# A change to a kernel

A Trainium2 kernel in raw Bass. Each change is traced through the code before it is run; then its result is given, and at the end why.

## The inputs

The reference program's inputs, by name, type and shape:

~~~text
x: float32 [4, 1024, 256]
ctx_1024: float32 [4, 77, 256]
fside_BxS_0: float32 [4, 1024]
mask_BxS2_bk0: bool [4, 77]
L0_xattn_ln_gamma: float32 [256]
L0_xattn_null_kv: float32 [2, 64]
L0_xattn_Wq: float32 [256, 512]
L0_xattn_Wkv: float32 [256, 1024]
L0_xattn_Wo: float32 [512, 256]
L0_xattn_out_gamma: float32 [256]
L0_xattn_w_gate: float32 [256, 8]
L0_xattn_w1: float32 [8, 256, 1024]
L0_xattn_w2: float32 [8, 1024, 256]
L0_ffn_gate_w: float32 [8, 256]
L0_ffn_W1: float32 [8, 256, 1024]
L0_ffn_b1: float32 [8, 1024]
L0_ffn_W2: float32 [8, 1024, 256]
L0_ffn_b2: float32 [8, 256]
L0_ffn_sW1: float32 [256, 1024]
L0_ffn_sb1: float32 [1024]
L0_ffn_sW2: float32 [1024, 256]
L0_ffn_sb2: float32 [256]
~~~

## The kernel

This version passes the check below. Parts that the changes do not touch are left out, as marked.

~~~python
from contextlib import ExitStack
# ... lines 2 to 7 stand in the diff
ACT = mybir.ActivationFunctionType
AX = mybir.AxisListType
ds = bass.ds
P = 128
B, N, D = 4, 1024, 256
KC = D // P
NCTX = 77
NK = NCTX + 1
H, DH = 8, 64
NQ = H * DH // P
SK = H * NK
PK = 640
PC = PK // P
E = 8
F = 1024
FC = F // P
CAP = 2 * N // E
THRESH = 0.2
T = B * N
NT = T // P
NP_ = NT // 2
TPB = N // P
R = 2 * P
RW = 272
CID = D + E
S1 = E * B * CAP
G1 = S1 // R
GS = T // R
G2 = (2 * T + E * (R - 1)) // R
S2 = G2 * R
SPARE = 2 * P
# ... lines 39 to 42 left out
def build(nc, io):
    with ExitStack() as ctx:
        def sb(name, shape, dt=F32):
            return ctx.enter_context(nc.sbuf_tensor(name, shape, dt))
        def sem(name):
            return ctx.enter_context(nc.semaphore(name))
        bank = [ctx.enter_context(nc.psum_tensor(f"bank{i}", [P, 512], F32)) for i in range(8)]
# ... lines 50 to 113 stand in the diff
        RB = sb("RB", [P, NT, E])
        rows6 = RB[:, :, 0:6]
        RT = sb("RT", [P, NT, E])
        OH = sb("OH", [P, 2, NT, E])
        TO = sb("TO", [P, 2, E, NT])
# ... lines 119 to 125 stand in the diff
        OHT = sb("OHT", [P, G2, E])
        oht2 = SCN[:].rearrange("p k e j -> p (k e j)")[:, 0:G2 * E].rearrange("p (t e) -> p t e", e=E)
# ... lines 128 to 139 stand in the diff
        (text_ready, textT_ps, textT_ready, att_ps, z_ready, rstd_ready, tanh_ready, a_ready,
         aT_ps, aT_ready, gate_ps, gate_ready) = (sem(n) for n in (
             "text_ready", "textT_ps", "textT_ready", "att_ps", "z_ready", "rstd_ready", "tanh_ready", "a_ready",
             "aT_ps", "aT_ready", "gate_ps", "gate_ready"))
        text_kept = [sem(f"text_kept{i}") for i in range(2)]
        a_kept = [sem(f"a_kept{i}") for i in range(2)]
        (score_ps, score_ready, max_ready, sub_ready, exp_ready, rec_ready, prob_ready, probT_ps,
         probT_ready) = (sem(n) for n in (
             "score_ps", "score_ready", "max_ready", "sub_ready", "exp_ready", "rec_ready", "prob_ready",
             "probT_ps", "probT_ready"))
        dve_self = sem("dve_self")
        rt_sub, rt_exp, rt_hot, rt_pos, rt_done = (sem(n) for n in ("rt_sub", "rt_exp", "rt_hot", "rt_pos", "rt_done"))
# ... lines 152 to 163 stand in the diff
        NPAR = 14
        NCONST = 12
        M2 = G1 + GS
        block = ctx.enter_context(nc.Block())
        def rows(dram, g, width=D):
            return dram[ds(g * R, R), 0:width].rearrange("(h p) d -> p h d", p=P)
        def run_steps(eng, step, lo, first, last, hi, chain=None, per=0):
            for s in range(lo, first):
                step(s, s % 2)
            with eng.Fori(first // 2, last // 2) as i:
                if chain:
                    chain.enter((i - first // 2) * per)
                step(2 * i, 0)
                step(2 * i + 1, 1)
                if chain:
                    chain.leave((last - first) // 2, per)
            for s in range(last, hi):
                step(s, s % 2)
# ... lines 182 to 187 left out
            def link(self, ins, scratch=None):
                ins.then_inc(self.own, 1)
                self.n += 1
                if scratch:
                    wait_apart(self.eng, scratch, self.own, self.base + self.n)
                else:
                    self.eng.wait_ge(self.own, self.base + self.n)
# ... lines 195 to 199 left out
        def known(s, least):
            return not isinstance(s, int) or s >= least
        def below(s, end):
            return not isinstance(s, int) or s < end
        @block.sync
        def _(sp):
# ... lines 206 to 215 left out
            for b in range(B):
                sp.dma_start(X[:, b * TPB:(b + 1) * TPB, :],
                             io["x"][b * N:(b + 1) * N, :].rearrange("(t p) d -> p t d", p=P)).then_inc(x_in, 16)
# ... lines 219 to 224 left out
            def copy_step(s, par):
                if below(s, NP_):
                    sp.wait_ge(text_ready, s + 1)
                    sp.dma_start(AR[:, ds(2 * s, 2), 0:D], text[par][:]).then_inc(text_kept[par], 16)
                if known(s, 3):
                    sp.wait_ge(a_ready, s - 2)
# ... lines 231 to 267 stand in the diff
                sp.dma_start(AR[:, ds(2 * s, 2), 0:D], text[par][:]).then_inc(xn_out[par], 16)
            run_steps(sp, xn_step, 0, 0, NP_, NP_)
# ... lines 270 to 307 stand in the diff
            sp.wait_ge(filled, 16 * 6)
        @block.tensor
        def _(pe):
            mm = nc.tensor.matmul
# ... lines 312 to 407 left out
            def count_slots(n, w, banks):
                pe.wait_ge(rt_hot, n)
                mm(banks[0], upper[:], OH[:, 0:w, :, :].rearrange("p k j e -> p (k j e)"), start=True, stop=True)
                mm(banks[1], ones[:], OH[:, 0:w, :, :].rearrange("p k j e -> p (k j e)"), start=True,
                   stop=True).then_inc(rt_pos, 1)
            count_slots(1, 2, (bank[5][:], bank[6][:]))
# ... lines 414 to 464 stand in the diff
                    if known(s, 1):
                        pe.wait_ge(cT_ready, s)
                    transposes(bank[0] if par == 0 else bank[6], text[par], cT_ps)
                if known(s, 1):
                    pe.wait_ge(cT_ready, s)
                    if known(s, 2):
                        pe.wait_ge(cg_ready, s - 1)
                    for u in range(2):
                        for k in range(KC):
                            last = mm(bank[7][:, u * E:(u + 1) * E], xnT[1 - par][:, u, k, :], wg2[:, k, :],
                                      start=(k == 0), stop=(k == KC - 1))
                    last.then_inc(cg_ps, 1)
            run_steps(pe, x2_step, 0, 2, NP_, NP_ + 1)
# ... lines 478 to 504 stand in the diff
            act.wait_ge(consts, NCONST)
            for dram, n in ((xs1, G1), (xs2, G2)):
                for h in range(2):
                    act.dma_start(dram[0:n * R, :].rearrange("(n h p) c -> h p n c", h=2, p=P)[h],
                                  fill[:, h, :].unsqueeze(1).broadcast_to([P, n, RW])).then_inc(filled, 16)
            act.dma_start(acc1[T:T + SPARE, :].rearrange("(h p) d -> p h d", p=P), fill[:, :, 0:D]).then_inc(filled, 16)
            act.dma_start(out[T:T + SPARE, :].rearrange("(h p) d -> p h d", p=P), fill[:, :, 0:D]).then_inc(filled, 16)
# ... lines 512 to 526 left out
            def att_step(s, par):
# ... lines 528 to 547 left out
                if below(s, NP_ - 1):
                    act.wait_ge(textT_ps, s + 2)
                    A_(tT[:].rearrange("p u k n -> p (u k n)"), bank[0][:], ACT.Copy).then_inc(textT_ready, 1)
                if C:
# ... lines 552 to 554 left out
                    A_(aT[:].rearrange("p u k n -> p (u k n)"), bank[6][:], ACT.Copy).then_inc(aT_ready, 1)
            run_steps(act, att_step, -1, 6, 14, NP_ + 3)
            def route_exp(n):
# ... lines 558 to 586 stand in the diff
            def x2_logits(s):
                act.wait_ge(cg_ps, s + 1)
                A_(LG[:, ds(2 * s, 2), :], bank[7][:, 0:2 * E].rearrange("p (u e) -> p u e", u=2), ACT.Copy).then_inc(cg_ready, 1)
            def x2_step(s, par):
                act.wait_ge(cT_ps, s + 1)
                A_(xnT[par][:].rearrange("p u k n -> p (u k n)"), bank[0 if par == 0 else 6][:], ACT.Copy).then_inc(cT_ready, 1)
                if known(s, 1):
                    x2_logits(s - 1)
            x2_tanh(0)
            for b in range(B):
                if b < B - 1:
                    x2_tanh(b + 1)
                first = b * TPB // 2
# ... lines 600 to 615 stand in the diff
            ve = nc.vector
            chain = Chain(v, dve_self)
# ... lines 618 to 628 left out
            def row_stats(t, n):
# ... lines 630 to 632 left out
                link(ve.tensor_tensor(t_b, m_e, m_o, ALU.add))
                link(ve.tensor_scalar(mean, t_b, 0.5, None, ALU.mult))
# ... lines 635 to 644 stand in the diff
            ve.tensor_scalar(maskb[:, :, 1:NK], mask8[:].rearrange("p (b n) -> p b n", b=B), FMAX, -FMAX, ALU.mult,
                             ALU.add).then_inc(maskb_ready, 1)
# ... lines 647 to 677 left out
            def att_step(s, par):
# ... lines 679 to 723 left out
                if C:
# ... lines 725 to 728 left out
                    ve.tensor_copy(nwt[:], rstd[:]).then_inc(rstd_ready, 1)
                if A:
                    mask_and_max(1)
                if L:
                    if known(s, 1):
# ... lines 734 to 740 stand in the diff
                    ve.tensor_copy(LG[:, ds(2 * s - 8, 2), :], bank[7][:, 0:2 * E].rearrange("p (u e) -> p u e", u=2))\
# ... lines 742 to 754 left out
            def softmax(n):
                link(ve.tensor_reduce(mx, LG[:], AX.X, ALU.max))
                ve.tensor_tensor(RA[:], LG[:], bc(mx), ALU.subtract).then_inc(rt_sub, 1)
# ... lines 758 to 814 left out
            def scale_out(g, par, free, metas, w):
                v.wait_ge(y_ps, g + 1)
# ... lines 817 to 820 left out
                last.then_inc(y_ready, 1)
            def moe1_out(g, k, e):
                par = k % 2
                def free():
# ... lines 825 to 859 stand in the diff
            combine_weights()
            link(ve.tensor_copy(POS[:, 1], hot1))
            ve.tensor_tensor(OH[:, 0], OH[:, 0], OH[:, 1], ALU.add).then_inc(rt_hot, 1)
# ... lines 863 to 873 stand in the diff
            link(ve.tensor_copy(tot, bank[7][:, NT * E:2 * NT * E].rearrange("p (j e) -> p e j", e=E)))
            link(ve.memset(TO[:, 1], 1.0))
            link(ve.memset(TO[:, 1, :, 0:1], 0.0))
            link(ve.tensor_tensor_scan(SCN[:, 0].rearrange("p e j -> p (e j)"), TO[:, 1].rearrange("p e j -> p (e j)"),
                                       tot.rearrange("p e j -> p (e j)"), 0.0, ALU.mult, ALU.add))
            count, tiles, end, start, off = (e8[:, i, :] for i in range(5))
# ... lines 880 to 885 stand in the diff
            link(ve.tensor_tensor_scan(end, ones[:, 0:E], tiles, 0.0, ALU.mult, ALU.add))
            link(ve.tensor_tensor(start, end, tiles, ALU.subtract))
            link(ve.tensor_scalar(off, start, float(R), None, ALU.mult))
            link(ve.tensor_tensor(POS[:, 0], POS[:, 0], te(off), ALU.add))
            pick(p1, hot1, POS[:, 0])
# ... lines 891 to 896 stand in the diff
            link(ve.tensor_tensor(OHT[:], OHT[:], oht2, ALU.mult))
# ... lines 898 to 913 stand in the diff
                    v.wait_ge(shared_out[par], 16 * GS // 2)
# ... lines 915 to 921 stand in the diff
            tiles_done = pool.alloc_register("tiles_done")
            po.memset(area[:, 0:2496], 0.0).then_inc(kb_zero, 1)
            po.memset(area[:, 2496:6592], 0.0).then_inc(kb_zero, 1)
# ... lines 925 to 930 left out
            def iota(dst, pattern, base=0, mult=0, wait=False):
                const(po.iota(dst, pattern, base=base, channel_multiplier=mult, allow_small_or_imprecise_dtypes=True), wait)
# ... lines 933 to 978 left out
            def scatter_add(dram, par, done):
                for u in range(2):
                    po.indirect_dma_start(dram, bass.IndirectOffsetOnAxis(ap=meta[par][:, u, E:E + 1].bitcast(I32), axis=0),
                                          y[par][:, u, :], None, compute_op=ALU.add).then_inc(done, 16)
            for i in range(2):
                pool.wait_ge(a_kept[i], 32 * NP_ // 2)
# ... lines 985 to 987 left out
            pool.wait_ge(rows_out, 16 * 2 * NT)
# ... lines 989 to 991 left out
            def tile_step(n, dram, sums, first, done):
                def step(t, par):
# ... lines 994 to 997 left out
                    if known(t, 1):
                        pool.reg_mov(tiles_done, first + t)
                        pool.wait_ge(rt_done, 1)
                        pool.wait_ge(y_ready, tiles_done)
                        scatter_add(sums, 1 - par, done)
# ... lines 1003 to 1015 stand in the diff
            for i in range(2):
                pool.wait_ge(shared_out[i], 16 * GS // 2)
            run_steps(pool, tile_step(G2, xs2, out, M2, added2), 0, 2, G2 - G2 % 2, G2 + 1)
def kernel(x, ctx_1024, fside_BxS_0, mask_BxS2_bk0, L0_xattn_ln_gamma, L0_xattn_null_kv, L0_xattn_Wq, L0_xattn_Wkv,
# ... lines 1020 to 1052 left out
    arrays, io = {}, {}
    for name, v in data.items():
        v = np.ascontiguousarray(v)
        arrays[f"in_{name}"] = v
        io[name] = nc.dram_tensor(f"in_{name}", v.shape, mybir.dt.from_np(v.dtype), kind="ExternalInput").ap()
    io["out"] = nc.dram_tensor("out_rows", (T + SPARE, D), F32, kind="ExternalOutput").ap()
# ... lines 1059 to 1061 left out
~~~

## The check

Each version is built for the chip and then run in the instruction-level simulator with its race detector on. The run must end, and the outputs must be finite and agree with the reference within bounds. A version can fail by a data race, a semaphore race, a deadlock, NaN or inf, wrong values, a read of memory that it has not written, or a refusal by the build. The simulator fills memory that was never written with NaN and refuses most reads of bytes that still belong to an earlier tile.

## Change 1, to the kernel above

~~~diff
--- before.py
+++ after.py
@@ -2,6 +2,7 @@
 import concourse.bass as bass
 from concourse import mybir
 F32 = mybir.dt.float32
+F32R = mybir.dt.float32r
 I32 = mybir.dt.int32
 U8 = mybir.dt.uint8
 ALU = mybir.AluOpType
@@ -50,64 +51,28 @@
         xs1 = nc.dram_tensor("xs1", [S1ROWS, RW], F32).ap()
         xs2 = nc.dram_tensor("xs2", [S2, RW], F32).ap()
         xn2 = nc.dram_tensor("xn2", [T, D], F32).ap()
+        x2b = nc.dram_tensor("x2b", [T, D], F32).ap()
         acc1 = nc.dram_tensor("acc1", [T + SPARE, D], F32).ap()
         out = io["out"]
-        X = sb("X", [P, NT, D])
         AR = sb("AR", [P, NT, RW])
         ident = sb("ident", [P, P])
         upper = sb("upper", [P, P])
         ones = sb("ones", [P, P])
         iota_e8 = sb("iota_e8", [P, E])
-        first_slot = sb("first_slot", [P, B, E])
-        spare_row = sb("spare_row", [P, 2, NT])
         iota_256k = sb("iota_256k", [P, NT // 2])
         iota_t = sb("iota_t", [P, G2])
         iota_e = sb("iota_e", [P, E])
-        seg1 = sb("seg1", [P, 2 * E * NT])
-        fill = sb("fill", [P, 2, RW])
-        nullc = sb("nullc", [P, 2])
-        gcol = sb("gcol", [P, KC])
-        ogam = sb("ogam", [P, D])
         sb2 = sb("sb2", [P, D])
-        mask8 = sb("mask8", [P, B * NCTX], U8)
-        maskb = sb("maskb", [P, B, NK])
         sb1 = sb("sb1", [P, FC])
-        prob = sb("prob", [P, NT])
-        wg1 = sb("wg1", [P, KC, E])
         wg2 = sb("wg2", [P, KC, E])
-        area = sb("area", [P, 12288])
-        KB = area[:, 0:2496].rearrange("p (b q c) -> p b q c", b=B, q=NQ)
-        VB = area[:, 2496:6592].rearrange("p (b q c) -> p b q c", b=B, q=NQ)
-        MQ = area[:, 6592:11584].rearrange("p (b k c) -> p b k c", b=B, k=KC)
-        w1b = [area[:, 4096 * i:4096 * i + 2048].rearrange("p (k f) -> p k f", k=KC) for i in range(2)]
-        w2b = [area[:, 4096 * i + 2048:4096 * i + 4096].rearrange("p (c d) -> p c d", c=FC) for i in range(2)]
-        area2 = sb("area2", [P, 5120])
-        VW = area2[:, :].rearrange("p (b c d) -> p b c d", b=B, c=PC)
-        hT = [area2[:, 2048 * i:2048 * i + 2048].rearrange("p (c r) -> p c r", c=FC) for i in range(2)]
-        xT = [area2[:, 4096 + 512 * i:4608 + 512 * i].rearrange("p (k r) -> p k r", k=KC) for i in range(2)]
-        area3 = sb("area3", [P, 4712])
-        wkv = area3[:, 0:2048].rearrange("p (k n) -> p k n", k=KC)
-        wqT = area3[:, 2048:3072].rearrange("p (q n) -> p q n", q=NQ)
-        wo = area3[:, 3072:4096].rearrange("p (q n) -> p q n", q=NQ)
-        ctxT = area3[:, 4096:4712].rearrange("p (k n) -> p k n", k=KC)
-        score = [[area3[:, PK * (2 * i + u):PK * (2 * i + u + 1)] for u in range(2)] for i in range(2)]
-        pT = [area3[:, PK * (4 + u):PK * (5 + u)].rearrange("p (c n) -> p c n", c=PC) for u in range(2)]
         b1b = [sb(f"b1b{i}", [P, FC]) for i in range(2)]
         b2b = [sb(f"b2b{i}", [P, D]) for i in range(2)]
         text = [sb(f"text{i}", [P, 2, D]) for i in range(2)]
-        tT = sb("tT", [P, 2, KC, P])
-        z = [sb(f"z{i}", [P, 2, D]) for i in range(2)]
-        act_a = [sb(f"act_a{i}", [P, 2, D]) for i in range(2)]
-        aT = sb("aT", [P, 2, KC, P])
-        xnT = [aT, tT]
-        smax = [[sb(f"smax{i}{u}", [P, H]) for u in range(2)] for i in range(2)]
-        ssum = [sb(f"ssum{u}", [P, H]) for u in range(2)]
-        srec = [sb(f"srec{u}", [P, H]) for u in range(2)]
-        st6 = sb("st6", [P, 2, 6])
-        mv_out = sb("mv_out", [P, 2, 2])
-        var = sb("var", [P, 2])
-        rstd = sb("rstd", [P, 2])
-        nwt = sb("nwt", [P, 2])
+        xr = text
+        y = [sb(f"y{i}", [P, 2, D]) for i in range(2)]
+        meta = [sb(f"meta{i}", [P, 2, E + 1]) for i in range(2)]
+        wsel = sb("wsel", [P, 2, E])
+        wv = sb("wv", [P, 2])
         ln = sb("ln", [P, 7, NT])
         LG = sb("LG", [P, NT, E])
         RA = sb("RA", [P, NT, E])
@@ -119,7 +84,6 @@
         SCN = sb("SCN", [P, 2, E, NT])
         POS = sb("POS", [P, 2, NT, E])
         v32 = sb("v32", [P, 16, NT])
-        m1c = sb("m1c", [P, B, E])
         slot = [sb(f"slot{k}", [P, NT], I32) for k in range(2)]
         cmp = TO[:].rearrange("p k e j -> p (k e j)")[:, 0:E * NT // 2].rearrange("p (e n) -> p e n", e=E)
         e8 = sb("e8", [P, 5, E])
@@ -128,12 +92,58 @@
         eidf = sb("eidf", [P, G2])
         eid = sb("eid", [P, G2], I32)
         cell_v = sb("cell_v", [P, 2])
-        xr = text
-        meta = [sb(f"meta{i}", [P, 2, E + 1]) for i in range(2)]
-        y = [sb(f"y{i}", [P, 2, D]) for i in range(2)]
-        yb = z[0]
-        wsel = sb("wsel", [P, 2, E])
-        wv = sb("wv", [P, 2])
+        with ExitStack() as first:
+            def sa(name, shape, dt=F32):
+                return first.enter_context(nc.sbuf_tensor(name, shape, dt))
+            X = sa("X", [P, NT, D])
+            area = sa("area", [P, 12288])
+            KB = area[:, 0:2496].rearrange("p (b q c) -> p b q c", b=B, q=NQ)
+            VB = area[:, 2496:6592].rearrange("p (b q c) -> p b q c", b=B, q=NQ)
+            MQ = area[:, 6592:11584].rearrange("p (b k c) -> p b k c", b=B, k=KC)
+            VW = sa("VW", [P, B, PC, D])
+            area3 = sa("area3", [P, 4712])
+            wkv = area3[:, 0:2048].rearrange("p (k n) -> p k n", k=KC)
+            wqT = area3[:, 2048:3072].rearrange("p (q n) -> p q n", q=NQ)
+            wo = area3[:, 3072:4096].rearrange("p (q n) -> p q n", q=NQ)
+            ctxT = area3[:, 4096:4712].rearrange("p (k n) -> p k n", k=KC)
+            score = [[area3[:, PK * (2 * i + u):PK * (2 * i + u + 1)] for u in range(2)] for i in range(2)]
+            pT = [area3[:, PK * (4 + u):PK * (5 + u)].rearrange("p (c n) -> p c n", c=PC) for u in range(2)]
+            z = [sa(f"z{i}", [P, 2, D]) for i in range(2)]
+            act_a = [sa(f"act_a{i}", [P, 2, D]) for i in range(2)]
+            tT = sa("tT", [P, 2, KC, P])
+            aT = sa("aT", [P, 2, KC, P])
+            smax = [[sa(f"smax{i}{u}", [P, H]) for u in range(2)] for i in range(2)]
+            ssum = [sa(f"ssum{u}", [P, H]) for u in range(2)]
+            srec = [sa(f"srec{u}", [P, H]) for u in range(2)]
+            st6 = sa("st6", [P, 2, 6])
+            mv_out = sa("mv_out", [P, 2, 2])
+            var = sa("var", [P, 2])
+            rstd = sa("rstd", [P, 2])
+            nwt = sa("nwt", [P, 2])
+            first_slot = sa("first_slot", [P, B, E])
+            spare_row = sa("spare_row", [P, 2, NT])
+            seg1 = sa("seg1", [P, 2 * E * NT])
+            m1c = sa("m1c", [P, B, E])
+            fill = sa("fill", [P, 2, RW])
+            nullc = sa("nullc", [P, 2])
+            gcol = sa("gcol", [P, KC])
+            ogam = sa("ogam", [P, D])
+            mask8 = sa("mask8", [P, B * NCTX], U8)
+            maskb = sa("maskb", [P, B, NK])
+            prob = sa("prob", [P, NT])
+            wg1 = sa("wg1", [P, KC, E])
+        raw = sb("raw", [P, 4, F])
+        w_h = [sb(f"w_h{i}", [P, 4, F], F32R) for i in range(2)]
+        w_l = [sb(f"w_l{i}", [P, 4, F], F32R) for i in range(2)]
+        h_h = [sb(f"h_h{i}", [P, FC, R], F32R) for i in range(2)]
+        h_l = [sb(f"h_l{i}", [P, FC, R], F32R) for i in range(2)]
+        x_h = [sb(f"x_h{i}", [P, KC, R], F32R) for i in range(2)]
+        x_l = [sb(f"x_l{i}", [P, KC, R], F32R) for i in range(2)]
+        gel = sb("gel", [P, FC // 2, 2 * R])
+        x2 = [raw[:, 2 * i:2 * i + 2, :].rearrange("p q f -> p (q f)").rearrange("p (t d) -> p t d", t=TPB)
+              for i in range(2)]
+        xnT = [gel[:, i, :].rearrange("p (u k n) -> p u k n", u=2, k=KC) for i in range(2)]
+        yb = sb("yb", [P, 2, D])
         x_in, par_in, filled, consts, kb_zero = sem("x_in"), sem("par_in"), sem("filled"), sem("consts"), sem("kb_zero")
         kv_ps, k_ev, v_ev, m_ps, m_ev, vw_ps, vw_ev, maskb_ready = (sem(n) for n in (
             "kv_ps", "k_ev", "v_ev", "m_ps", "m_ev", "vw_ps", "vw_ev", "maskb_ready"))
@@ -152,12 +162,17 @@
         rows_out, rows_out2 = sem("rows_out"), sem("rows_out2")
         x_rows = [sem(f"x_rows{i}") for i in range(2)]
         meta_in = [sem(f"meta_in{i}") for i in range(2)]
-        w1_in = [sem(f"w1_in{i}") for i in range(2)]
-        w2_in = [sem(f"w2_in{i}") for i in range(2)]
+        b1_in = [sem(f"b1_in{i}") for i in range(2)]
+        b2_in = [sem(f"b2_in{i}") for i in range(2)]
+        w1_in, w2_in, w_high, w_low, x_low, h_low, gelu_done = (sem(n) for n in (
+            "w1_in", "w2_in", "w_high", "w_low", "x_low", "h_low", "gelu_done"))
         shared_out = [sem(f"shared_out{i}") for i in range(2)]
         xT_ps, xT_ready, h_ps, h_ready, y_ps, y_ready, added1, added2 = (sem(n) for n in (
             "xT_ps", "xT_ready", "h_ps", "h_ready", "y_ps", "y_ready", "added1", "added2"))
         acc_in = [sem(f"acc_in{b}") for b in range(B)]
+        x2_in = [sem(f"x2_in{b}") for b in range(B)]
+        x2_kept = [sem(f"x2_kept{b}") for b in range(B)]
+        y_in = [sem(f"y_in{i}") for i in range(2)]
         xn_out = [sem(f"xn_out{i}") for i in range(2)]
         c_tanh, c_norm, c_bias, cT_ps, cT_ready, cg_ps, cg_ready = (sem(n) for n in (
             "c_tanh", "c_norm", "c_bias", "cT_ps", "cT_ready", "cg_ps", "cg_ready"))
@@ -231,37 +246,40 @@
                     sp.dma_start(AR[:, ds(2 * s - 6, 2), 0:D], act_a[1 - par][:]).then_inc(a_kept[1 - par], 16)
                     sp.dma_start(rows(acc1, s - 3), act_a[1 - par][:]).then_inc(a_kept[1 - par], 16)
             run_steps(sp, copy_step, 0, 4, NP_, NP_ + 3)
-            def w1_load(e, name, wb):
-                sp.dma_start(w1b[wb], io[name][ds(e, 1), :, :].rearrange("o p (k f) -> p (o k) f", k=KC)).then_inc(w1_in[wb], 16)
-            def w2_load(e, name, wb):
-                sp.dma_start(w2b[wb], io[name][ds(e, 1), :, :].rearrange("o p (c d) -> p (o c) d", c=FC)).then_inc(w2_in[wb], 16)
+            def w1_load(n, e, name):
+                if known(n, 1):
+                    sp.wait_ge(w_low, 4 * n - 2)
+                sp.dma_start(raw[:, 0:2, :], io[name][ds(e, 1), :, :].rearrange("o p (k f) -> p (o k) f", k=KC)).then_inc(w1_in, 16)
+            def w2_load(n, e, name):
+                if known(n, 1):
+                    sp.wait_ge(w_low, 4 * n)
+                sp.dma_start(raw[:, 2:4, :], io[name][ds(e, 1), :, :].rearrange("o p (h f) -> p (o h) f", h=2)).then_inc(w2_in, 16)
             sp.wait_ge(att_ps, NP_)
-            for e in range(2):
-                w1_load(e, "W1a", e)
-                w2_load(e, "W2a", e)
+            w1_load(0, 0, "W1a")
+            w2_load(0, 0, "W2a")
             sp.wait_ge(rows_out, 16 * 2 * NT)
             def x_load(g, par, src):
                 if known(g, 2):
                     sp.wait_ge(xT_ps, g - 1)
                 sp.dma_start(xr[par][:], src).then_inc(x_rows[par], 16)
-            for g in range(8):
-                x_load(g, g % 2, rows(xs1, g))
-            with sp.Fori(1, E // 2) as i:
-                for h in range(2):
-                    sp.wait_ge(h_ps, 4 * (8 * i - 4 + 4 * h))
-                    w1_load(2 * i + h, "W1a", h)
-                    sp.wait_ge(y_ps, 8 * i - 4 + 4 * h)
-                    w2_load(2 * i + h, "W2a", h)
-                    for k in range(4):
-                        x_load(8 * i + 4 * h + k, k % 2, rows(xs1, 8 * i + 4 * h + k))
-            sp.wait_ge(h_ps, 4 * (G1 - 4))
-            w1_load(0, "sW1", 0)
-            sp.wait_ge(y_ps, G1 - 4)
-            w2_load(0, "sW2", 0)
+            def moe1_loads(e, following, names):
+                for k in range(4):
+                    g = 4 * e + k
+                    x_load(g, k % 2, rows(xs1, g))
+                    if k == 1:
+                        w1_load(e + 1, following, names[0])
+                w2_load(e + 1, following, names[1])
+            moe1_loads(0, 1, ("W1a", "W2a"))
+            with sp.Fori(1, E - 1) as e:
+                moe1_loads(e, e + 1, ("W1a", "W2a"))
+            moe1_loads(E - 1, 0, ("sW1", "sW2"))
             sp.wait_ge(added1, 32 * G1)
+            sp.wait_ge(w_low, 4 * E + 4)
             for b in range(B):
                 sp.dma_start(AR[:, b * TPB:(b + 1) * TPB, 0:D],
                              acc1[b * N:(b + 1) * N, :].rearrange("(t p) d -> p t d", p=P)).then_inc(acc_in[b], 16)
+                if b < 2:
+                    sp.dma_start(x2[b], io["x"][b * N:(b + 1) * N, :].rearrange("(t p) d -> p t d", p=P)).then_inc(x2_in[b], 16)
             def xn_step(s, par):
                 sp.wait_ge(c_norm, s + 1)
                 sp.dma_start(rows(xn2, s), text[par][:]).then_inc(xn_out[par], 16)
@@ -270,38 +288,42 @@
             for i in range(2):
                 sp.wait_ge(xn_out[i], 32 * NP_ // 2)
             sp.wait_ge(cT_ps, NP_)
+            for b in range(B):
+                sp.wait_ge(x2_kept[b], 16)
             for t in range(2):
                 x_load(G1 + t, t, rows(xn2, t))
+                sp.dma_start(y[t][:], rows(x2b, t)).then_inc(y_in[t], 16)
             def shared_store(t, par):
                 sp.wait_ge(y_ready, G1 + t + 1)
                 sp.dma_start(rows(out, t), y[par][:]).then_inc(shared_out[par], 16)
             def shared_step(t, par):
                 x_load(G1 + t + 2, par, rows(xn2, t + 2))
                 shared_store(t, par)
+                sp.wait_ge(shared_out[par], 16 * (t // 2 + 1))
+                sp.dma_start(y[par][:], rows(x2b, t + 2)).then_inc(y_in[par], 16)
             run_steps(sp, shared_step, 0, 0, GS - 2, GS - 2)
             sp.wait_ge(rt_done, 2)
             sp.wait_ge(rows_out2, 16 * 2 * NT)
-            def routed_w(t, wb):
+            def routed_w(t, par):
                 e = sp.value_load(eid[0:1, ds(t, 1)], min_val=0, max_val=E - 1)
-                last = G1 if not known(t, 1) else M2 + t - 1
-                sp.wait_ge(h_ps, 4 * last)
-                w1_load(e, "W1b", wb)
-                sp.wait_ge(h_ready, 4 * last)
-                sp.dma_start(b1b[wb][:], io["b1"][ds(e, 1), :, :].rearrange("o p c -> p (o c)")).then_inc(w1_in[wb], 16)
-                sp.wait_ge(y_ps, last)
-                w2_load(e, "W2b", wb)
-                sp.wait_ge(y_ready, last)
-                sp.dma_start(b2b[wb][:], io["b2"][ds(e, 1), :].broadcast_to([P, D])).then_inc(w2_in[wb], 16)
-            routed_w(0, 1)
+                g, n = M2 + t, E + 1 + t
+                w1_load(n, e, "W1b")
+                if known(t, 2):
+                    sp.wait_ge(h_ready, 4 * g - 4)
+                sp.dma_start(b1b[par][:], io["b1"][ds(e, 1), :, :].rearrange("o p c -> p (o c)")).then_inc(b1_in[par], 16)
+                w2_load(n, e, "W2b")
+                if known(t, 2):
+                    sp.wait_ge(y_ready, g - 1)
+                sp.dma_start(b2b[par][:], io["b2"][ds(e, 1), :].broadcast_to([P, D])).then_inc(b2_in[par], 16)
             for t in (GS - 2, GS - 1):
                 x_load(G1 + t + 2, t % 2, rows(xs2, t + 2 - GS))
                 shared_store(t, t % 2)
+            routed_w(0, 0)
             def routed_step(t, par):
-                x_load(M2 + t + 2, par, rows(xs2, t + 2))
-                routed_w(t + 1, par)
-            last = G2 - 2 - G2 % 2
-            run_steps(sp, routed_step, 0, 2, last, G2 - 2)
-            routed_w(G2 - 1, (G2 - 2) % 2)
+                if below(t, G2 - 2):
+                    x_load(M2 + t + 2, par, rows(xs2, t + 2))
+                routed_w(t + 1, 1 - par)
+            run_steps(sp, routed_step, 0, 2, G2 - 3 - (G2 - 3) % 2, G2 - 1)
             sp.wait_ge(added2, 32 * G2)
             for i in range(2):
                 sp.wait_ge(shared_out[i], 16 * GS // 2)
@@ -414,51 +436,56 @@
             def x_turn(g, par):
                 pe.wait_ge(x_rows[par], 16 * (g // 2 + 1))
                 if known(g, 1):
-                    pe.wait_ge(xT_ready, g)
+                    pe.wait_ge(x_low, g)
                 for k in range(KC):
                     for u in range(2):
                         last = nc.tensor.transpose(bank[0][:, k * R + u * P:k * R + (u + 1) * P],
                                                    xr[par][:, u, k * P:(k + 1) * P], ident[:])
                 last.then_inc(xT_ps, 1)
-            def first_product(g, par, wb, arrived):
-                pe.wait_ge(xT_ready, g + 1)
-                if arrived is not None:
-                    pe.wait_ge(w1_in[wb], arrived)
+            def product(dst, lhs, rhs, chunks):
+                for c in range(chunks):
+                    for n, (p, q) in enumerate(((0, 0), (0, 1), (1, 0))):
+                        last = mm(dst, lhs(c, p), rhs(c, q), start=(c == 0 and n == 0), stop=(c == chunks - 1 and n == 2))
+                return last
+            def first_product(g, par, n, wb):
+                pe.wait_ge(x_low, g + 1)
+                if n is not None:
+                    pe.wait_ge(w_low, 4 * n + 2)
                 for j in range(FC // 2):
                     if known(g, 1):
-                        pe.wait_ge(h_ready, 4 * (g - 1) + j + 1)
+                        pe.wait_ge(h_low, 4 * (g - 1) + j + 1)
                     for c in (2 * j, 2 * j + 1):
-                        for k in range(KC):
-                            last = mm(bank[1 + j][:, (c % 2) * R:(c % 2 + 1) * R], w1b[wb][:, k, c * P:(c + 1) * P],
-                                      xT[par][:, k, :], start=(k == 0), stop=(k == KC - 1))
+                        last = product(bank[1 + j][:, (c % 2) * R:(c % 2 + 1) * R],
+                                       lambda k, part: (w_h, w_l)[part][wb][:, k, c * P:(c + 1) * P],
+                                       lambda k, part: (x_h, x_l)[part][par][:, k, :], KC)
                     last.then_inc(h_ps, 1)
-            def second_product(g, par, wb, arrived):
-                pe.wait_ge(h_ready, 4 * g + 4)
-                if arrived is not None:
-                    pe.wait_ge(w2_in[wb], arrived)
+            def second_product(g, par, n, wb):
+                pe.wait_ge(h_low, 4 * g + 4)
+                if n is not None:
+                    pe.wait_ge(w_low, 4 * n + 4)
                 if known(g, 2):
                     pe.wait_ge(y_ready, g - 1)
                 for u in range(2):
-                    for c in range(FC):
-                        last = mm(bank[5 + par][:, u * D:(u + 1) * D], hT[par][:, c, u * P:(u + 1) * P], w2b[wb][:, c, :],
-                                  start=(c == 0), stop=(c == FC - 1))
+                    last = product(bank[5 + par][:, u * D:(u + 1) * D],
+                                   lambda c, part: (h_h, h_l)[part][par][:, c, u * P:(u + 1) * P],
+                                   lambda c, part: (w_h, w_l)[part][wb][:, 2 + c // 4, (c % 4) * D:(c % 4 + 1) * D], FC)
                 last.then_inc(y_ps, 1)
             x_turn(0, 0)
             def moe1_pair(i):
                 for k in range(8):
                     g = 8 * i + k
-                    if not (isinstance(g, int) and g == G1 - 1):
+                    if below(g, G1 - 1):
                         x_turn(g + 1, (k + 1) % 2)
-                    first_product(g, k % 2, k // 4, 16 * (i + 1) if k % 4 == 0 else None)
+                    first_product(g, k % 2, 2 * i + k // 4 if k % 4 == 0 else None, k // 4)
                     if known(g, 1):
                         kb = (k - 1) % 8
-                        n = i + 1 if k else i
-                        second_product(g - 1, (k - 1) % 2, kb // 4, 16 * n if kb % 4 == 0 else None)
+                        e = 2 * i + k // 4 if k else 2 * i - 1
+                        second_product(g - 1, (k - 1) % 2, e if kb % 4 == 0 else None, kb // 4)
             moe1_pair(0)
             with pe.Fori(1, E // 2 - 1) as i:
                 moe1_pair(i)
             moe1_pair(E // 2 - 1)
-            second_product(G1 - 1, 1, 1, None)
+            second_product(G1 - 1, 1, None, 1)
             def x2_step(s, par):
                 if below(s, NP_):
                     pe.wait_ge(c_norm, s + 1)
@@ -478,27 +505,22 @@
             def shared_step(t, par):
                 g = G1 + t
                 x_turn(g + 1, 1 - par)
-                first_product(g, par, 0, 16 * 5 if isinstance(t, int) and t == 0 else None)
+                first_product(g, par, None if known(t, 1) else E, 0)
                 if known(t, 1):
-                    second_product(g - 1, 1 - par, 0, 16 * 5 if isinstance(t, int) and t == 1 else None)
+                    second_product(g - 1, 1 - par, E if isinstance(t, int) and t == 1 else None, 0)
             x_turn(G1, 0)
             shared_step(0, 0)
             shared_step(1, 1)
             count_slots(2, 1, (bank[7][:, 0:NT * E], bank[7][:, NT * E:2 * NT * E]))
             run_steps(pe, shared_step, 2, 2, GS, GS)
-            def landed(t, par):
-                return (80 if par else 64) + 32 * (t // 2 + 1)
             def routed_step(t, par):
-                g = M2 + t
+                g, n = M2 + t, E + 1 + t
                 if below(t, G2 - 1):
                     x_turn(g + 1, 1 - par)
-                first_product(g, par, 1 - par, landed(t, par))
-                if known(t, 1):
-                    second_product(g - 1, 1 - par, par, landed(t - 1, 1 - par))
-                else:
-                    second_product(g - 1, 1 - par, 0, None)
+                first_product(g, par, n, 1 - par)
+                second_product(g - 1, 1 - par, n - 1 if known(t, 1) else None, par)
             run_steps(pe, routed_step, 0, 2, G2 - 1 - (G2 - 1) % 2, G2)
-            second_product(M2 + G2 - 1, (G2 - 1) % 2, G2 % 2, landed(G2 - 1, (G2 - 1) % 2))
+            second_product(M2 + G2 - 1, (G2 - 1) % 2, E + G2, G2 % 2)
         @block.scalar
         def _(act):
             A_ = nc.scalar.activation
@@ -558,29 +580,36 @@
                 act.wait_ge(rt_sub, n)
                 A_(RA[:], RA[:], ACT.Exp).then_inc(rt_exp, 1)
             route_exp(1)
-            def x_turn(g, par):
+            def x_high(g, par):
                 act.wait_ge(xT_ps, g + 1)
                 if known(g, 2):
                     act.wait_ge(h_ps, 4 * (g - 1))
-                A_(xT[par].rearrange("p k r -> p (k r)"), bank[0][:], ACT.Copy).then_inc(xT_ready, 1)
-            def hidden(g, par, gelu_bias):
-                if known(g, 2):
-                    act.wait_ge(y_ps, g - 1)
-                for j in range(FC // 2):
-                    act.wait_ge(h_ps, 4 * g + j + 1)
-                    if gelu_bias is None:
-                        last = A_(hT[par][:, 2 * j:2 * j + 2, :].rearrange("p c r -> p (c r)"), bank[1 + j][:], ACT.Relu)
-                    else:
-                        for c in (2 * j, 2 * j + 1):
-                            last = A_(hT[par][:, c, :], bank[1 + j][:, (c % 2) * R:(c % 2 + 1) * R], ACT.Gelu,
-                                      bias=gelu_bias[:, c:c + 1])
-                    last.then_inc(h_ready, 1)
-            def moe1_step(g, par):
-                if below(g, G1 - 1):
-                    x_turn(g + 1, 1 - par)
-                hidden(g, par, None)
-            x_turn(0, 0)
-            run_steps(act, moe1_step, 0, 2, G1 - 2, G1)
+                A_(x_h[par][:].rearrange("p k r -> p (k r)"), bank[0][:], ACT.Copy).then_inc(xT_ready, 1)
+            def w_part(n, q, wb, landed=True):
+                act.wait_ge((w1_in, w2_in)[q // 2], 16 * (n + 1))
+                A_(w_h[wb][:, q, :], raw[:, q, :], ACT.Copy).then_inc(w_high, 1)
+            def pair_of(buf, par, j):
+                return buf[par][:, 2 * j:2 * j + 2, :].rearrange("p c r -> p (c r)")
+            for i in range(2):
+                act.wait_ge(a_kept[i], 32 * NP_ // 2)
+            for q in range(4):
+                w_part(0, q, 0)
+            x_high(0, 0)
+            def moe1_pair(i):
+                for k in range(8):
+                    g, e = 8 * i + k, 2 * i + k // 4
+                    if below(g, G1 - 1):
+                        x_high(g + 1, (k + 1) % 2)
+                    if known(g, 2):
+                        act.wait_ge(y_ps, g - 1)
+                    for j in range(FC // 2):
+                        act.wait_ge(h_ps, 4 * g + j + 1)
+                        A_(pair_of(h_h, k % 2, j), bank[1 + j][:], ACT.Relu).then_inc(h_ready, 1)
+                    w_part(e + 1, k % 4, 1 - k // 4)
+            moe1_pair(0)
+            with act.Fori(1, E // 2 - 1) as i:
+                moe1_pair(i)
+            moe1_pair(E // 2 - 1)
             def x2_tanh(b):
                 act.wait_ge(acc_in[b], 16)
                 A_(AR[:, b * TPB:(b + 1) * TPB, 0:D], AR[:, b * TPB:(b + 1) * TPB, 0:D], ACT.Tanh).then_inc(c_tanh, 1)
@@ -600,16 +629,37 @@
                 run_steps(act, x2_step, first, max(first, 2), first + TPB // 2, first + TPB // 2)
             x2_logits(NP_ - 1)
             route_exp(2)
+            def hidden(g, par, bias):
+                act.wait_ge(y_ps, g - 1)
+                for j in range(FC // 2 + 1):
+                    if j < FC // 2:
+                        act.wait_ge(h_ps, 4 * g + j + 1)
+                        act.wait_ge(h_low, 4 * g - 3 + j)
+                        for c in (2 * j, 2 * j + 1):
+                            last = A_(gel[:, j, (c % 2) * R:(c % 2 + 1) * R], bank[1 + j][:, (c % 2) * R:(c % 2 + 1) * R],
+                                      ACT.Gelu, bias=bias[:, c:c + 1])
+                        last.then_inc(gelu_done, 1)
+                    if j:
+                        act.wait_ge(gelu_done, 4 * (g - G1) + j)
+                        A_(pair_of(h_h, par, j - 1), gel[:, j - 1, :], ACT.Copy).then_inc(h_ready, 1)
             def shared_step(t, par):
-                x_turn(G1 + t + 1, 1 - par)
+                x_high(G1 + t + 1, 1 - par)
                 hidden(G1 + t, par, sb1)
-            x_turn(G1, 0)
+            x_high(G1, 0)
             run_steps(act, shared_step, 0, 2, GS, GS)
+            for q in range(2):
+                w_part(E + 1, q, 1)
             def routed_step(t, par):
+                g, n = M2 + t, E + 1 + t
                 if below(t, G2 - 1):
-                    x_turn(M2 + t + 1, 1 - par)
-                act.wait_ge(w1_in[1 - par], (80 if par else 64) + 32 * (t // 2 + 1))
-                hidden(M2 + t, par, b1b[1 - par])
+                    x_high(g + 1, 1 - par)
+                act.wait_ge(b1_in[par], 16 * (t // 2 + 1))
+                hidden(g, par, b1b[par])
+                for q in (2, 3):
+                    w_part(n, q, 1 - par)
+                if below(t, G2 - 1):
+                    for q in (0, 1):
+                        w_part(n + 1, q, par)
             run_steps(act, routed_step, 0, 2, G2 - 1 - (G2 - 1) % 2, G2)
         @block.vector
         def _(v):
@@ -635,10 +685,10 @@
                 link(ve.scalar_tensor_tensor(t_b, t_a, 0.25, t_a, ALU.mult, ALU.mult))
                 link(ve.tensor_tensor(t_c, v_e, v_o, ALU.add))
                 link(ve.scalar_tensor_tensor(t_a, t_c, 1.0 / D, t_b, ALU.mult, ALU.add))
-            def row(t):
-                return X[:, ds(t, 1), :].rearrange("p o d -> p (o d)")
-            def normed(t, u, dst):
-                return ve.tensor_scalar(dst, row(t), ln[:, 0, ds(t, 1)], ln[:, 1, ds(t, 1)], ALU.subtract, ALU.mult)
+            def row(rows, t):
+                return rows[:, ds(t, 1), :].rearrange("p o d -> p (o d)")
+            def normed(t, dst, src):
+                return ve.tensor_scalar(dst, src, ln[:, 0, ds(t, 1)], ln[:, 1, ds(t, 1)], ALU.subtract, ALU.mult)
             v.wait_ge(par_in, 16 * NPAR)
             v.wait_ge(kb_zero, 2)
             link(ve.memset(maskb[:], 0.0))
@@ -734,7 +784,7 @@
                         v.wait_ge(textT_ps, s)
                         v.wait_ge(text_kept[1 - par], 16 * ((s - 1) // 2 + 1))
                     for u in range(2):
-                        last = normed(2 * s + 2 + u, u, text[1 - par][:, u, :])
+                        last = normed(2 * s + 2 + u, text[1 - par][:, u, :], row(X, 2 * s + 2 + u))
                     last.then_inc(text_ready, 1)
                 if G:
                     v.wait_ge(gate_ps, s - 3)
@@ -825,35 +875,72 @@
                     if known(g, 2):
                         v.wait_ge(added1, 32 * (g - 1))
                 scale_out(g, par, free, 16 * (g // 2 + 1), lambda u: meta[par][:, u, ds(e, 1)])
-            for g in range(8):
-                moe1_out(g, g, g // 4)
-            with v.Fori(1, E // 2) as i:
+            def w_rest(n, q, wb):
+                v.wait_ge(w_high, 4 * n + q + 1)
+                ve.tensor_tensor(w_l[wb][:, q, :], raw[:, q, :], w_h[wb][:, q, :].bitcast(F32), ALU.subtract).then_inc(w_low, 1)
+            def x_rest(g, par):
+                v.wait_ge(xT_ready, g + 1)
+                ve.tensor_tensor(x_l[par][:].rearrange("p k r -> p (k r)"), bank[0][:],
+                                 x_h[par][:].rearrange("p k r -> p (k r)").bitcast(F32), ALU.subtract).then_inc(x_low, 1)
+            def pair_of(buf, par, j):
+                return buf[par][:, 2 * j:2 * j + 2, :].rearrange("p c r -> p (c r)")
+            for i in range(2):
+                v.wait_ge(a_kept[i], 32 * NP_ // 2)
+            for q in range(4):
+                w_rest(0, q, 0)
+            x_rest(0, 0)
+            def moe1_pair(i):
                 for k in range(8):
-                    moe1_out(8 * i + k, k, 2 * i + k // 4)
+                    g, e = 8 * i + k, 2 * i + k // 4
+                    if below(g, G1 - 1):
+                        x_rest(g + 1, (k + 1) % 2)
+                    for j in range(FC // 2):
+                        v.wait_ge(h_ready, 4 * g + j + 1)
+                        ve.scalar_tensor_tensor(pair_of(h_l, k % 2, j), bank[1 + j][:], 0.0,
+                                                pair_of(h_h, k % 2, j).bitcast(F32), ALU.max, ALU.subtract).then_inc(h_low, 1)
+                    w_rest(e + 1, k % 4, 1 - k // 4)
+                    if known(g, 1):
+                        moe1_out(g - 1, (k - 1) % 8, 2 * i + k // 4 - (1 if k % 4 == 0 else 0))
+            moe1_pair(0)
+            with v.Fori(1, E // 2 - 1) as i:
+                moe1_pair(i)
+            moe1_pair(E // 2 - 1)
+            moe1_out(G1 - 1, 1, E - 1)
             def x2_batch(b):
                 at = slice(b * TPB, (b + 1) * TPB)
                 v.wait_ge(c_tanh, b + 1)
-                link(ve.tensor_tensor(X[:, at, :], X[:, at, :], AR[:, at, 0:D], ALU.add))
-                for t in range(b * TPB, (b + 1) * TPB):
-                    last = ve.bn_stats(rows6[:, t, :], X[:, t, :])
+                v.wait_ge(x2_in[b], 16)
+                link(ve.tensor_tensor(x2[b % 2], x2[b % 2], AR[:, at, 0:D], ALU.add))
+                for t in range(TPB):
+                    last = ve.bn_stats(rows6[:, b * TPB + t, :], x2[b % 2][:, t, :])
                 link(last)
                 row_stats(b * TPB, TPB)
                 link(ve.tensor_scalar(t_b[:, at], t_a[:, at], EPS, None, ALU.add))
                 rsqrt(r1[:, at], t_b[:, at], t_c[:, at])
-            def x2_step(s, par):
+            def x2_step(s, par, b):
                 if known(s, 2):
                     v.wait_ge(cT_ps, s - 1)
                     v.wait_ge(xn_out[par], 32 * (s // 2))
                 for u in range(2):
-                    last = normed(2 * s + u, u, text[par][:, u, :])
+                    last = normed(2 * s + u, text[par][:, u, :], row(x2[b % 2], 2 * s + u - b * TPB))
                 last.then_inc(c_norm, 1)
             for b in range(B):
                 x2_batch(b)
                 first = b * TPB // 2
-                run_steps(v, x2_step, first, max(first, 2), first + TPB // 2, first + TPB // 2)
+                run_steps(v, lambda s, par: x2_step(s, par, b), first, max(first, 2), first + TPB // 2, first + TPB // 2)
             v.wait_ge(cg_ready, NP_)
+            def gelu_rest(g, par):
+                for j in range(FC // 2):
+                    v.wait_ge(h_ready, 4 * g + j + 1)
+                    ve.tensor_tensor(pair_of(h_l, par, j), gel[:, j, :], pair_of(h_h, par, j).bitcast(F32),
+                                     ALU.subtract).then_inc(h_low, 1)
+            def shared_rest(t, par):
+                x_rest(G1 + t + 1, 1 - par)
+                gelu_rest(G1 + t, par)
+            x_rest(G1, 0)
             softmax(2)
             top(RA[:], g1, hot1)
+            shared_rest(0, 0)
             link(ve.scalar_tensor_tensor(RA[:], hot1, -2.0, RA[:], ALU.mult, ALU.add))
             top(RA[:], g2, hot2)
             gate_weights(0.0)
@@ -863,11 +950,10 @@
             both, hot1 = OH[:, 0], POS[:, 1]
             def shared_out_step(t, par):
                 v.wait_ge(y_ps, G1 + t + 1)
-                v.wait_ge(c_bias, t + 1)
-                if known(t, 2):
-                    v.wait_ge(shared_out[par], 16 * (t // 2))
-                ve.tensor_tensor(y[par][:], bank[5 + par][:].rearrange("p (u d) -> p u d", u=2), X[:, ds(2 * t, 2), :],
+                v.wait_ge(y_in[par], 16 * (t // 2 + 1))
+                ve.tensor_tensor(y[par][:], bank[5 + par][:].rearrange("p (u d) -> p u d", u=2), y[par][:],
                                  ALU.add).then_inc(y_ready, 1)
+            shared_rest(1, 1)
             shared_out_step(0, 0)
             v.wait_ge(rt_pos, 2)
             tot, pos = TO[:, 0], bank[7][:, 0:NT * E].rearrange("p (j e) -> p j e", e=E)
@@ -880,6 +966,8 @@
             link(ve.tensor_copy(count, SCN[:, 0, :, NT - 1]))
             link(ve.tensor_tensor(SCN[:, 0], SCN[:, 0], tot, ALU.subtract))
             link(ve.tensor_tensor(POS[:, 0], pos, SCN[:, 0].rearrange("p e j -> p j e"), ALU.add))
+            shared_rest(2, 0)
+            shared_out_step(1, 1)
             link(ve.tensor_tensor(cmp, iota_256k[:].unsqueeze(1).broadcast_to([P, E, NT // 2]),
                                   count.unsqueeze(2).broadcast_to([P, E, NT // 2]), ALU.is_lt))
             link(ve.tensor_reduce(tiles, cmp, AX.X, ALU.add))
@@ -891,6 +979,8 @@
             pick(p2, hot2, POS[:, 0])
             link(ve.tensor_copy(slot[0][:], p1))
             link(ve.tensor_copy(slot[1][:], p2))
+            shared_rest(3, 1)
+            shared_out_step(2, 0)
             it = iota_t[:].unsqueeze(2).broadcast_to([P, G2, E])
             link(ve.tensor_tensor(OHT[:], it, start.unsqueeze(1).broadcast_to([P, G2, E]), ALU.is_ge))
             link(ve.tensor_tensor(oht2, it, end.unsqueeze(1).broadcast_to([P, G2, E]), ALU.is_lt))
@@ -898,16 +988,21 @@
             link(ve.tensor_tensor(oht2, OHT[:], iota_e[:].unsqueeze(1).broadcast_to([P, G2, E]), ALU.mult))
             link(ve.tensor_reduce(eidf[:], oht2, AX.X, ALU.add))
             ve.tensor_copy(eid[:], eidf[:]).then_inc(rt_done, 1)
-            run_steps(v, shared_out_step, 1, 2, GS, GS)
+            def shared_step(t, par):
+                shared_rest(t, par)
+                shared_out_step(t - 1, 1 - par)
+            run_steps(v, shared_step, 4, 4, GS, GS)
+            for q in range(2):
+                w_rest(E + 1, q, 1)
             def routed_out(t, par):
                 g = M2 + t
                 v.wait_ge(meta_in[par], 16 * (G1 // 2 + t // 2 + 1))
                 link(ve.tensor_tensor(wsel[:], meta[par][:, :, 0:E], OHT[:, ds(t, 1), :].broadcast_to([P, 2, E]), ALU.mult))
                 link(ve.tensor_reduce(wv[:], wsel[:], AX.X, ALU.add))
                 v.wait_ge(y_ps, g + 1)
-                v.wait_ge(w2_in[1 - par], (80 if par else 64) + 32 * (t // 2 + 1))
+                v.wait_ge(b2_in[par], 16 * (t // 2 + 1))
                 link(ve.tensor_tensor(yb[:], bank[5 + par][:].rearrange("p (u d) -> p u d", u=2),
-                                      b2b[1 - par][:].unsqueeze(1).broadcast_to([P, 2, D]), ALU.add))
+                                      b2b[par][:].unsqueeze(1).broadcast_to([P, 2, D]), ALU.add))
                 if known(t, 2):
                     v.wait_ge(added2, 32 * (t - 1))
                 else:
@@ -915,7 +1010,22 @@
                 for u in range(2):
                     last = ve.tensor_scalar(y[par][:, u, :], yb[:, u, :], wv[:, u:u + 1], None, ALU.mult)
                 last.then_inc(y_ready, 1)
-            run_steps(v, routed_out, 0, 2, G2 - 1 - (G2 - 1) % 2, G2, chain, 2 * 3)
+            def routed_step(t, par):
+                g, n = M2 + t, E + 1 + t
+                if below(t, G2 - 1):
+                    x_rest(g + 1, 1 - par)
+                gelu_rest(g, par)
+                for q in (2, 3):
+                    w_rest(n, q, 1 - par)
+                if below(t, G2 - 1):
+                    for q in (0, 1):
+                        w_rest(n + 1, q, par)
+                if known(t, 1):
+                    routed_out(t - 1, 1 - par)
+                else:
+                    shared_out_step(GS - 1, 1)
+            run_steps(v, routed_step, 0, 4, G2 - 1 - (G2 - 1) % 2, G2, chain, 2 * 3)
+            routed_out(G2 - 1, (G2 - 1) % 2)
         @block.gpsimd
         def _(pool):
             po = nc.gpsimd
@@ -1003,13 +1113,19 @@
                 return step
             run_steps(pool, tile_step(G1, xs1, acc1, 0, added1), 0, 2, G1, G1 + 1)
             pool.wait_ge(added1, 32 * G1)
-            def x2_bias(s, par):
+            def x2_bias(s, b):
                 pool.wait_ge(c_norm, s + 1)
-                xp = X[:, ds(2 * s, 2), :]
+                xp = x2[b % 2][:, ds(2 * s - b * TPB, 2), :]
                 po.tensor_tensor(xp, xp, sb2[:].unsqueeze(1).broadcast_to([P, 2, D]), ALU.add).then_inc(c_bias, 1)
-            run_steps(pool, x2_bias, 0, 0, NP_, NP_)
-            for i in range(2):
-                pool.wait_ge(xn_out[i], 32 * NP_ // 2)
+            for b in range(B):
+                first = b * TPB // 2
+                run_steps(pool, lambda s, par: x2_bias(s, b), first, first, first + TPB // 2, first + TPB // 2)
+                pool.wait_ge(c_bias, first + TPB // 2)
+                po.dma_start(x2b[b * N:(b + 1) * N, :].rearrange("(t p) d -> p t d", p=P), x2[b % 2]).then_inc(x2_kept[b], 16)
+                if b < 2:
+                    pool.wait_ge(x2_kept[b], 16)
+                    po.dma_start(x2[b % 2], io["x"][(b + 2) * N:(b + 3) * N, :].rearrange("(t p) d -> p t d", p=P))\
+                      .then_inc(x2_in[b + 2], 16)
             pool.wait_ge(rt_done, 2)
             scatter_rows(xs2, rows_out2)
             pool.wait_ge(rows_out2, 16 * 2 * NT)
~~~

### Trace

1. Hunks in order.
 - Names: F32R added.
 - Allocation: X, area, VW, area3, z, act_a, tT, aT and small tensors move into a closed stack `first`. raw, w_h, w_l, h_h, h_l, x_h, x_l, gel and yb then take that space. x2 is a view of raw and xnT a view of gel.
 - Semaphores: b1_in, b2_in, w_high, w_low, x_low, h_low, gelu_done, x2_in, x2_kept and y_in added; w1_in and w2_in become single.
 - sync: weight loads go to raw; x2, y and x2b DMAs are added; `routed_w(0, ...)` moves below the last shared stores.
 - tensor: three-term products, waits on x_low, h_low, w_low.
 - scalar: x_high, w_part, and hidden with gel.
 - vector: w_rest, x_rest, gelu_rest, interleaved with routing round 2.
 - gpsimd: x2_bias on x2, plus x2b stores.

2. Constants: CAP=256, G1=32, GS=16, G2=39, NP_=16, M2=48, E=8.

3. Overlay in bytes. First set: X 0–32768, area to 81920, VW to 102400, area3 to 121248, z to 125344, act_a to 129440, tT to 131488, aT to 133536. Second set: raw to 16384, four w buffers to 81920, h to 114688, x to 122880, gel to 131072, yb to 133120. The second set ends inside aT, so fill, seg1 and the other constants keep their bytes, and the space needed does not grow. raw covers X rows 0–15; sync has waited for `att_ps` 16 and, in copy_step, for `a_ready` up to 16. Scalar and vector both wait `a_kept[i], 32 * NP_ // 2` before the other buffers. Some lines that read X are left out. No overlap shows in the printed lines.

4. Can raw be overwritten early? `w1_load(n)` waits `w_low, 4 * n - 2`, which is w_rest(n-1, 1); `w2_load(n)` waits 4n, which is w_rest(n-1, 3). w_rest follows w_high, so both readers are done. That closes it. w_h: w_part(e+1, q) at step g=4e+q overwrites expert e-1. Its first products ended before `h_ps, 4 * g + j + 1`. For q=2, g=4e+2 and `y_ps, g - 1` = 4e+1 covers second_product(4e-1), the last reader.

5. Banks in round 1. Bank 0: ACT copies, xT_ready, DVE subtracts, x_low, then PE's `x_low, g`. Banks 1–4: h_ps, h_ready, h_low, then PE. Banks 5 and 6: second_product(g) waits y_ready g-1. Each access is chained to the next, so ACT and DVE never meet in a bank. The DVE subtraction takes one PSUM input and one SBUF input; the Trainium skill allows a Vector instruction at most one tensor input from PSUM, so that is legal.

6. Does round 1 advance? At g=0 DVE needs x_rest(1), so xT_ready 2; ACT issues x_high(1) first in its step; PE issues x_turn(1) after x_low 1. moe1_out(g-1) comes after w_rest(e+1, k%4), which needs w1_load(e+1), issued at k=1 after x_load(4e+1). That x_load needs xT_ps 4e, already reached. At the last trip, i=3, k=7, g=31, x_turn(32) and x_rest(32) are skipped everywhere by `below(g, G1 - 1)`. Weights n=8 are loaded. Counts at the end: xT_ready 32, x_low 32, w_low 36, w1_in 144, y_ready 32. sync's `w_low, 4 * E + 4` = 36 is met.

7. x2 phase. x2[0] and x2[1] fill after w_low 36. Pool waits c_norm for each step, adds sb2, waits c_bias, stores x2b, waits x2_kept, and loads batches 2 and 3. DVE's batch 2 waits x2_in[2], whose producer needs only batch 0's c_norm. xnT in gel: PE's last reads end before `cg_ps, NP_`, which ACT awaits in x2_logits(15). This phase can finish.

8. Turn into the shared phase: who sends xT_ready 33? DVE runs `v.wait_ge(cg_ready, NP_)`, then `x_rest(G1, 0)`, whose first line is `v.wait_ge(xT_ready, g + 1)` = 33, and only afterwards `softmax(2)`, which holds `.then_inc(rt_sub, 1)`. ACT runs `x2_logits(NP_ - 1)`, then `route_exp(2)`, which is `act.wait_ge(rt_sub, n)` with n=2, and only afterwards `x_high(G1, 0)`.

9. Can either side be met otherwise? rt_sub's printed increment is in softmax; softmax(1) gave 1, and the second one stands behind DVE's wait. xT_ready's increment is in x_high alone, which has run for g=0 to 31, giving 32. The x2 phase's own copies use cT_ready, not xT_ready. So DVE waits for 33 from ACT, and ACT waits for rt_sub 2 from DVE. Both wait inside their own instruction streams, and the Trainium skill describes the engines as independent streams meeting only through semaphores, so nothing releases either one. The cycle is closed with exact counts and no timing in it.

10. Remaining places. In sync, `shared_store(GS - 1, ...)` waits y_ready 48 before `routed_w(0, 0)`. DVE's shared_step covers t=4 to 15, so shared_out_step reaches 14 and y_ready reaches 47. Next comes `w_rest(E + 1, q, 1)`, needing w_high 37, hence ACT's w_part(9, 0), hence w1_in 160. That tenth load is in routed_w(0, 0), behind sync's wait. shared_out_step(15) stands in routed_step(0), after w_rest. This is a second closed cycle, reached only if the first were absent.

11. Weighing. No race, unwritten read or space fault shows in the printed lines before the x2 phase ends. The cycle of step 8 holds on every schedule and is met first; step 10's is later and equally certain. The forecast is a deadlock just after the gating logits of the second round, with ACT at rt_sub 2 and DVE at xT_ready 33.

Verdict before the run: it deadlocks (chance of passing: 3 in 100).

### Result

The version deadlocked.

~~~text
DeadlockException: Deadlock detected!
simulate(): machine quiescent with 25 timeline(s) still parked — deadlock:
  core 0 I-10378: parked on SemWait { wait: SyncWait { sync_type: semaphore, id: 143, ant_name: Some("rt_done"), wait_mode: sem_ge_imm, wait_value: Some(2), wait_reg: None }, receive_overhead_ns: 8 }
  core 0 I-10700: parked on SemWait { wait: SyncWait { sync_type: semaphore, id: 168, ant_name: Some("y_ready"), wait_mode: sem_ge_reg, wait_value: None, wait_reg: Some("SP_tmp_327") }, receive_overhead_ns: 0 }
  core 0 I-4319: parked on SemWait { wait: SyncWait { sync_type: semaphore, id: 158, ant_name: Some("x_low"), wait_mode: sem_ge_imm, wait_value: Some(33), wait_reg: None }, receive_overhead_ns: 29 }
  core 0 I-6316: parked on SemWait { wait: SyncWait { sync_type: semaphore, id: 139, ant_name: Some("rt_sub"), wait_mode: sem_ge_imm, wait_value: Some(2), wait_reg: None }, receive_overhead_ns: 8 }
  core 0 I-9178: parked on SemWait { wait: SyncWait { sync_type: semaphore, id: 164, ant_name: Some("xT_ready"), wait_mode: sem_ge_imm, wait_value: Some(33), wait_reg: None }, receive_overhead_ns: 7 }
[cut]
~~~

## Trying a fix

Steps 8 and 9 found it: rt_sub 2 is ACT's wait, xT_ready 33 DVE's; x_low 33 follows. softmax(2) must precede x_rest(G1, 0). Step 10's cycle needs routed_w(0, 0) earlier; w1_load(10) behind shared_store(15) repeats it, so shared_out_step(15) must precede w_rest(10).

~~~diff
--- before.py
+++ after.py
@@ -316,8 +316,8 @@
                     sp.wait_ge(y_ready, g - 1)
                 sp.dma_start(b2b[par][:], io["b2"][ds(e, 1), :].broadcast_to([P, D])).then_inc(b2_in[par], 16)
+            routed_w(0, 0)
             for t in (GS - 2, GS - 1):
                 x_load(G1 + t + 2, t % 2, rows(xs2, t + 2 - GS))
                 shared_store(t, t % 2)
-            routed_w(0, 0)
             def routed_step(t, par):
                 if below(t, G2 - 2):
@@ -938,6 +938,6 @@
                 x_rest(G1 + t + 1, 1 - par)
                 gelu_rest(G1 + t, par)
+            softmax(2)
             x_rest(G1, 0)
-            softmax(2)
             top(RA[:], g1, hot1)
             shared_rest(0, 0)
@@ -995,4 +995,5 @@
             for q in range(2):
                 w_rest(E + 1, q, 1)
+            shared_out_step(GS - 1, 1)
             def routed_out(t, par):
                 g = M2 + t
@@ -1023,6 +1024,4 @@
                 if known(t, 1):
                     routed_out(t - 1, 1 - par)
-                else:
-                    shared_out_step(GS - 1, 1)
             run_steps(v, routed_step, 0, 4, G2 - 1 - (G2 - 1) % 2, G2, chain, 2 * 3)
             routed_out(G2 - 1, (G2 - 1) % 2)
~~~

rt_sub 2 now precedes the wait for xT_ready 33. The tenth loads precede shared_store(15), so w_low 38 frees first_product(48), then second_product(47), y_ps 48 and y_ready 48. That releases w1_load(10), for which DVE's step 0 waits. The increments and the link count are unchanged. raw is free after x2_kept. The remaining risk is the routed phase, which has not run yet, its left-out Pool lines and the values. Chance of passing: 77 in 100.

The patched version passed the check.

The run confirms the three reorderings only together; the patched version was not run on a chip. The patch cures the fault and keeps the split copies and the three-term products. It does put back two orders that the change had altered: `routed_w(0, ...)` stands ahead of the last two shared stores again, and the last `shared_out_step` ahead of the routed steps. DVE now waits `y_ps` 48 before `x_rest(49)`, which the fault does not require. "softmax(2) must precede x_rest(G1, 0)" is too strong: ACT's `x_high` ahead of `route_exp(2)` also breaks that cycle. "must precede w_rest(10)" is too: sync could issue `w1_load(10)` before `shared_store(15)`. "needs routed_w(0, 0) earlier" is too strong as well: PE's `second_product(47)` ahead of `first_product(48)`, with `shared_out_step(15)` ahead of `w_rest(9)`, would also break step 10's cycle.

## Why change 1 failed

The deciding rule is in the code's wait order: an engine's wait may not stand before the increment that its partner needs first. The Trainium skill calls the engines independent streams joined by semaphores and lists unsatisfiable waits as a cause of hangs, so a chip would hang too; not run.

The kernel before the change had one ACT copy into xT and no DVE subtraction of bank 0 before `softmax(2)`.

The second rule concerns sync: a weight load may not stand behind a store that waits for a result which DVE produces only after splitting those weights. Before the change `routed_w(0, 1)` stood ahead of the last two shared stores, and DVE finished every `shared_out_step` before any routed work.

The trace in hindsight. The forecast was right. Steps 8 and 9 decided it.

Step 6 is partly false: "which needs w1_load(e+1)" holds for k%4 of 0 and 1; for 2 and 3 the rows come with `w2_load(e + 1)`, issued after `x_load` of 4e+3. Step 7 is false in "needs only batch 0's c_norm": the load also waits `c_bias` 4 and `x2_kept[0]`. Neither alters the finding.

The parked DVE wait shows that its x2 steps finish. Step 10's second cycle recounts correctly but was not run; behind it the same store also held back `w1_load(10)`, which step 10 does not mention. The patched version removes both. Step 3 could not see the left-out lines that read X.

To carry over. When a change adds a wait between two engines, as the split of one copy over both does here, set their program orders side by side around every older handshake, and check that neither engine's new wait stands before the increment that the other needs first. Do the same for a queue of loads and stores: no store's wait may hold back a load that its own result needs.
